# A change to a kernel

A Trainium2 kernel in Tile for eight cores. Each change is traced through the code before it is run; then its result is given, and at the end why.

## The inputs

From the reference program:

~~~python
kernel_name = 'mk_conv_preact_d2_conv_nchw128_c6f1c3'
~~~

The reference program's inputs, by name, type and shape, before any split over the cores:

~~~text
x: bfloat16 [104, 128, 16, 16]
L0_conv_w_in: bfloat16 [384, 128]
L0_conv_b_in: bfloat16 [384]
L0_conv_w_out: bfloat16 [128, 128]
L0_conv_b_out: bfloat16 [128]
L1_conv_w_down: bfloat16 [128, 128, 9]
L1_conv_w_up: bfloat16 [128, 128, 9]
L1_conv_w_right: bfloat16 [128, 128, 9]
L1_conv_w_left: bfloat16 [128, 128, 9]
~~~

## The kernel

This version passes the check below.

~~~python
import math
import concourse.bass as bass
import concourse.tile as tile
from concourse import mybir
from concourse.kernels.custom_comms.operand import get_peer_info
from concourse.libnrt import PhysicalAddress, logical_to_physical_core_id
AF = mybir.ActivationFunctionType
ALU = mybir.AluOpType
F32 = mybir.dt.float32
BF16 = mybir.dt.bfloat16
PSUM = bass.MemoryType.PSUM
ET = mybir.EngineType
NH = 4
DH = 32
L = 256
NT = 21
NO = 13
SHIFT = 82.0
RING = lambda i, j: 2 + 8 * i + j % 8
NODES0 = (
    [RING(0, j) for j in range(4)]
    + [RING(1, j) for j in range(4)]
    + [RING(2, j) for j in range(4)]
    + [0]
    + [RING(0, 4), RING(0, 7), 1, RING(1, 4), RING(1, 7), RING(2, 4), RING(2, 7), RING(2, 6)]
)
def mirror(n):
    if n < 2:
        return 1 - n
    i, j = divmod(n - 2, 8)
    return RING(2 - i, j + 4)
NODES1 = [mirror(n) for n in NODES0]
def neighbours(n):
    if n == 0:
        return [RING(2, j) for j in (0, 2, 4, 6)]
    if n == 1:
        return [RING(0, j) for j in (0, 2, 4, 6)]
    i, j = divmod(n - 2, 8)
    out = [RING(i, j - 1), RING(i, j + 1)]
    if i > 0:
        out.append(RING(i - 1, j))
    if i < 2:
        out.append(RING(i + 1, j))
    if j % 2 == 0 and i == 0:
        out.append(1)
    if j % 2 == 0 and i == 2:
        out.append(0)
    return out
EDGES = [[NODES0.index(m) for m in neighbours(NODES0[t])] for t in range(NO)]
for _t in range(NO):
    assert sorted(NODES1[s] for s in EDGES[_t]) == sorted(neighbours(NODES1[_t]))
GROUPS = [(0, 4), (4, 5), (9, 4)]
BLOCKS = [(0, 4), (4, 4), (13, 3), (16, 2), (8, 5), (18, 3)]
ORDER = [1, 2, 0, 3] + list(range(4, NO))
RANK = {i: k for k, (b, n) in enumerate(BLOCKS) for i in range(b, b + n)}
def input_shard_spec():
    return {"x": (("core_a", "core_b"), None, None, None)}
def runs(first, count):
    out = []
    k = first
    while k < first + count:
        n = 1
        while (
            k + n < first + count
            and NODES0[k + n] == NODES0[k] + n
            and NODES1[k + n] == NODES1[k] + n
        ):
            n += 1
        out.append((k, n, NODES0[k], NODES1[k]))
        k += n
    return out
def physical(logical, arm):
    return PhysicalAddress.from_phys(logical_to_physical_core_id(logical, arm.node_id_4), node_id=arm.node_id_4)
def dma_mask(logical, arm):
    return get_peer_info(physical(logical, arm), physical(logical - logical % 8, arm)).peer_dma_mask
def kernel(tc, ins, outs):
    nc = tc.nc
    x, out = ins["x"], outs[0]
    pid = nc.sync.partition_id()
    half = pid % 2
    with (
        tc.tile_pool(name="const", bufs=1) as cp,
        tc.tile_pool(name="work", bufs=2) as wp,
        tc.tile_pool(name="psum", bufs=1, space=PSUM) as pp,
    ):
        X = cp.tile([128, NT, L], BF16, name="X")
        for b0, bn in BLOCKS:
            for k, n, n0, n1 in runs(b0, bn):
                off = n0 + half * (n1 - n0)
                nc.sync.dma_start(
                    out=X[:, k : k + n, :],
                    in_=x[bass.ds(off, n)].rearrange("n c h w -> c n (h w)"),
                )
        w_in = cp.tile([128, 3, 128], BF16, name="w_in")
        nc.scalar.dma_start(out=w_in[:], in_=ins["L0_conv_w_in"][:, :].rearrange("(g o) c -> o g c", g=3))
        b_in = cp.tile([128, 3, 1], BF16, name="b_in")
        nc.scalar.dma_start(out=b_in[:], in_=ins["L0_conv_b_in"][:].rearrange("(g o u) -> o g u", g=3, u=1))
        w_o = cp.tile([128, 128], BF16, name="w_o")
        nc.gpsimd.dma_start(out=w_o[:], in_=ins["L0_conv_w_out"][:, :])
        b_o = cp.tile([128, 1], BF16, name="b_o")
        nc.gpsimd.dma_start(out=b_o[:], in_=ins["L0_conv_b_out"][:].rearrange("(o u) -> o u", u=1))
        wc = cp.tile([128, 4, 128, 9], BF16, name="wc")
        gmat = cp.tile([128, 32, 4], F32, name="gmat")
        nc.gpsimd.memset(gmat[:], 0.25)
        nc.gpsimd.affine_select(
            out=gmat[:], in_=gmat[:], compare_op=ALU.is_ge, fill=0.0, base=0,
            pattern=[[-4, 32], [0, 4]], channel_multiplier=1,
        )
        nc.gpsimd.affine_select(
            out=gmat[:], in_=gmat[:], compare_op=ALU.is_ge, fill=0.0, base=3,
            pattern=[[4, 32], [0, 4]], channel_multiplier=-1,
        )
        ident = cp.tile([128, 128], BF16, name="ident")
        nc.gpsimd.memset(ident[:], 0.0)
        nc.gpsimd.affine_select(
            out=ident[:], in_=ident[:], compare_op=ALU.not_equal, fill=1.0, base=0,
            pattern=[[-1, 128]], channel_multiplier=1,
        )
        mhalf = cp.tile([128, 5], F32, name="mhalf")
        nc.gpsimd.memset(mhalf[:], -0.5)
        V = cp.tile([128, NT, 2, NH, DH + 1], BF16, name="V")
        nc.gpsimd.memset(V[:, :, :, :, DH : DH + 1], 1.0)
        for p, k in enumerate(("L1_conv_w_down", "L1_conv_w_up", "L1_conv_w_right", "L1_conv_w_left")):
            nc.gpsimd.dma_start(out=wc[:, p], in_=ins[k][:, :, :])
        bq = cp.tile([128, 1], F32, name="bq")
        nc.vector.tensor_copy(bq[:], b_in[:, 0])
        def bank(shape, name, dt=F32, tag="C"):
            return pp.tile(shape, dt, name=name, tag=tag)
        def two_banks(shape, name, dt=F32):
            return pp.tile(shape, dt, name=name, tag="S", bufs=3)
        wt = cp.tile([128, 4, 128], BF16, name="wt")
        ps = two_banks([128, 3, 128], "ps_w", BF16)
        for g in range(3):
            nc.tensor.transpose(ps[:, g], w_in[:, g], ident[:])
        nc.scalar.copy(wt[:, 0:3], ps[:])
        wqT, wkT, wvT, woT = (wt[:, g] for g in range(4))
        bo = cp.tile([128, 1], F32, name="bo")
        def output_weights():
            po = bank([128, 128], "ps_wo", BF16)
            nc.tensor.transpose(po[:], w_o[:], ident[:])
            nc.vector.tensor_copy(wt[:, 3], po[:])
            psb = bank([128, 1], "ps_b")
            nc.tensor.matmul(psb[:], lhsT=woT, rhs=b_in[:, 2], start=True, stop=True)
            nc.vector.tensor_tensor(bo[:], psb[:], b_o[:], op=ALU.add)
        def norm_coeffs(st, n, tag):
            sq = wp.tile([128, n], F32, name="sq_" + tag, tag="sq", bufs=3)
            nc.vector.tensor_tensor(sq[:], st[:, :, 0], st[:, :, 0], op=ALU.mult)
            nc.vector.tensor_tensor(st[:, :, 1], sq[:], st[:, :, 1], op=ALU.add)
            gp = bank([128, n, 2], "gp_" + tag)
            nc.tensor.matmul(gp[:], lhsT=gmat[:].rearrange("p a b -> p (a b)"), rhs=st, start=True, stop=True)
            gm = wp.tile([128, n, 2], F32, name="gm_" + tag, tag="gm", bufs=3)
            nc.vector.tensor_copy(gm[:], gp[:])
            var = wp.tile([128, n], F32, name="var_" + tag, tag="var", bufs=3)
            nc.vector.tensor_tensor(var[:], gm[:, :, 0], gm[:, :, 0], op=ALU.mult)
            nc.vector.scalar_tensor_tensor(
                var[:], in0=gm[:, :, 1], scalar=1e-5, in1=var[:], op0=ALU.add, op1=ALU.subtract
            )
            nc.vector.tensor_scalar(var[:], var[:], 1e-5, None, op0=ALU.max)
            sc = wp.tile([128, n], F32, name="sc_" + tag, tag="sc", bufs=3)
            nc.gpsimd.tensor_tensor(sc[:], var[:], mhalf[:, :n], op=ALU.pow)
            sh = wp.tile([128, n], F32, name="sh_" + tag, tag="sh", bufs=3)
            nc.vector.scalar_tensor_tensor(sh[:], in0=gm[:, :, 0], scalar=-1.0, in1=sc[:], op0=ALU.mult, op1=ALU.mult)
            return sc, sh
        xn = cp.tile([128, NT, L], BF16, name="xn")
        kT = cp.tile([128, NT, L], BF16, name="kT")
        qT = cp.tile([128, NO, L], BF16, name="qT")
        def block_norm(bi):
            b0, bn = BLOCKS[bi]
            st = wp.tile([128, bn, 2], F32, name="st%d" % bi, tag="st", bufs=3)
            for i in range(bn):
                s6 = wp.tile([128, 6], F32, name="s6", tag="s6", bufs=4)
                nc.vector.bn_stats(s6[:], X[:, b0 + i, :])
                nc.vector.bn_aggr(st[:, i], s6[:])
            sc, sh = norm_coeffs(st[:], bn, "b%d" % bi)
            for i in range(bn):
                nc.vector.tensor_scalar(
                    xn[:, b0 + i, :], X[:, b0 + i, :], sc[:, i : i + 1], sh[:, i : i + 1],
                    op0=ALU.mult, op1=ALU.add,
                )
        def project(a, cn, early=False):
            new = two_banks if early else bank
            pk = new([128, cn, L], "pk")
            for u in range(0, cn, 2):
                w = min(2, cn - u)
                nc.tensor.matmul(pk[:, u : u + w], lhsT=wkT, rhs=xn[:, a + u : a + u + w], start=True, stop=True)
            if early:
                nc.scalar.copy(kT[:, a : a + cn], pk[:])
            else:
                nc.vector.tensor_copy(kT[:, a : a + cn], pk[:])
            if a < NO:
                pq = new([128, cn, L], "pq")
                for u in range(0, cn, 2):
                    w = min(2, cn - u)
                    nc.tensor.matmul(pq[:, u : u + w], lhsT=wqT, rhs=xn[:, a + u : a + u + w], start=True, stop=True)
                nc.vector.tensor_scalar(qT[:, a : a + cn], pq[:], bq[:], None, op0=ALU.add)
            pv = new([128, 2 * cn, 128], "pv")
            for u in range(2 * cn):
                nc.tensor.matmul(
                    pv[:, u], lhsT=xn[:, a + u // 2, (u % 2) * 128 : (u % 2) * 128 + 128], rhs=wvT,
                    start=True, stop=True,
                )
            nc.vector.tensor_copy(
                V[:, a : a + cn].rearrange("p n c h d -> p (n c) h d")[:, :, :, 0:DH],
                pv[:].rearrange("p u (h d) -> p u h d", h=NH),
            )
        def block(bi):
            b0, bn = BLOCKS[bi]
            block_norm(bi)
            step = 4 if bi == 0 else 2
            for c0 in range(0, bn, step):
                project(b0 + c0, min(step, bn - c0), early=bi == 0)
        x1 = cp.tile([128, NO, L], BF16, name="x1")
        st2 = cp.tile([128, NO, 2], F32, name="st2")
        rz = cp.tile([128, NO, 2, NH, 1], F32, name="rz")
        inv = 1.0 / math.sqrt(DH)
        exps = []
        def scores(t, s):
            S = [two_banks([128, 2, 2, L], "S") for _ in range(2)]
            for ch in range(2):
                for h in range(NH):
                    r = slice(32 * h, 32 * h + 32)
                    m = nc.tensor.matmul(
                        S[h // 2][:, h % 2, ch], lhsT=kT[r, s, ch * 128 : ch * 128 + 128], rhs=qT[r, t, :],
                        start=True, stop=True,
                    )
            return S
        def attend(t):
            O = pp.tile([128, 2, NH, DH + 1], F32, name="O", tag="O")
            edges = sorted(EDGES[t], key=lambda s: RANK[s])
            first = True
            for s in edges:
                S = scores(t, s)
                for hp in range(2):
                    P = wp.tile([128, 2, 2, L], BF16, name="P", tag="P", bufs=6)
                    nc.scalar.activation(P[:], S[hp][:], AF.Exp, scale=inv, bias=-SHIFT)
                    for ch in range(2):
                        for h in range(2):
                            for qc in range(2):
                                nc.tensor.matmul(
                                    O[:, qc, 2 * hp + h, :],
                                    lhsT=P[:, h, ch, qc * 128 : qc * 128 + 128],
                                    rhs=V[:, s, ch, 2 * hp + h, :],
                                    start=first, stop=s == edges[-1] and ch == 1, skip_group_check=True,
                                )
                                first = False
            nc.vector.reciprocal(rz[:, t], O[:, :, :, DH : DH + 1])
            A = wp.tile([128, 2, NH, DH], BF16, name="A", tag="A")
            nc.vector.tensor_tensor(A[:], O[:, :, :, 0:DH], rz[:, t].to_broadcast([128, 2, NH, DH]), op=ALU.mult)
            pt = bank([128, 2, 128], "pt", BF16, tag="O")
            for qc in range(2):
                nc.tensor.transpose(pt[:, qc], A[:, qc].rearrange("p h d -> p (h d)"), ident[:])
            AT = wp.tile([128, L], BF16, name="AT", tag="AT")
            nc.vector.tensor_copy(AT[:], pt[:].rearrange("p a b -> p (a b)"))
            po = bank([128, L], "po", tag="O")
            nc.tensor.matmul(po[:], lhsT=woT, rhs=AT[:], start=True, stop=True)
            nc.vector.scalar_tensor_tensor(x1[:, t], in0=po[:], scalar=bo[:], in1=X[:, t], op0=ALU.add, op1=ALU.add)
            s6 = wp.tile([128, 6], F32, name="s6b", tag="s6", bufs=4)
            nc.vector.bn_stats(s6[:], x1[:, t])
            nc.vector.bn_aggr(st2[:, t], s6[:])
        wcT = cp.tile([128, 4, 9, 128], BF16, name="wcT")
        def conv_weights(p):
            for k0, kn in ((0, 5), (5, 4)):
                pw = bank([128, kn, 128], "pw", BF16)
                for k in range(kn):
                    nc.tensor.transpose(pw[:, k], wc[:, p, :, k0 + k], ident[:])
                nc.vector.tensor_copy(wcT[:, p, k0 : k0 + kn], pw[:])
        Y = [cp.tile([128, 16, n, 16], BF16, name="Y%d" % g) for g, (_, n) in enumerate(GROUPS)]
        Y2 = [cp.tile([128, 16, n, 16], BF16, name="Y2%d" % g) for g, (_, n) in enumerate(GROUPS)]
        R = [cp.tile([128, n, 16, 16], BF16, name="R%d" % g) for g, (_, n) in enumerate(GROUPS)]
        TAPS = [4, 3, 5, 2, 6, 1, 7, 0, 8]
        def normalize2(g):
            a, n = GROUPS[g]
            sc, sh = norm_coeffs(st2[:, a : a + n], n, "g%d" % g)
            for i in range(n):
                nc.vector.tensor_scalar(
                    Y[g][:, :, i, :], x1[:, a + i].rearrange("p (h w) -> p h w", h=16),
                    sc[:, i : i + 1], sh[:, i : i + 1], op0=ALU.mult, op1=ALU.add,
                )
        def step(new, g, p, prev, cur, dst):
            n = GROUPS[g][1]
            pc = new([128, n, 16], "pc")
            for i, k in enumerate(TAPS):
                d = k - 4
                lo, hi = max(0, -d), min(16, 16 - d)
                nc.tensor.matmul(
                    pc[:, :, lo:hi], lhsT=wcT[:, p, k], rhs=prev[:, :, lo + d : hi + d],
                    start=i == 0, stop=i == 8,
                )
            nc.vector.scalar_tensor_tensor(dst, in0=pc[:], scalar=0.0, in1=cur, op0=ALU.max, op1=ALU.add)
        def conv_step(g, k, new=bank):
            y, y2 = Y[g], Y2[g]
            p, i = k // 15, k % 15 + 1
            r = 15 - i
            if p == 0:
                step(new, g, 0, y[:, i - 1], y[:, i], y[:, i])
            elif p == 1:
                step(new, g, 1, y[:, r + 1], y[:, r], y[:, r])
            elif p == 2:
                if i == 1:
                    nc.vector.tensor_copy(y2[:, 0], y[:, :, :, 0].rearrange("p h n -> p n h"))
                step(new, g, 2, y2[:, i - 1], y[:, :, :, i].rearrange("p h n -> p n h"), y2[:, i])
            else:
                step(new, g, 3, y2[:, r + 1], y2[:, r], y2[:, r])
                if r == 8:
                    residual(nc.gpsimd, g, 8, 8)
                elif r == 4:
                    residual(nc.gpsimd, g, 4, 4)
                elif r == 0:
                    residual(nc.vector, g, 0, 4)
        def residual(eng, g, w0, wn):
            a, n = GROUPS[g]
            eng.tensor_tensor(
                R[g][:, :, :, w0 : w0 + wn],
                x1[:, a : a + n].rearrange("p n (h w) -> p n h w", h=16)[:, :, :, w0 : w0 + wn],
                Y2[g][:, w0 : w0 + wn, :, :].rearrange("p w n h -> p n h w"),
                op=ALU.add,
            )
        block(0)
        block(1)
        block(2)
        output_weights()
        attend(1)
        attend(2)
        block(3)
        attend(0)
        block(4)
        attend(3)
        block(5)
        for p in range(4):
            conv_weights(p)
        normalize2(0)
        for t in range(4, 9):
            attend(t)
        for t in range(9, 13):
            attend(t)
        EARLY = 12
        for k in range(60):
            conv_step(0, k)
        normalize2(1)
        for k in range(EARLY):
            conv_step(1, k)
        normalize2(2)
        for k in range(60):
            if k + EARLY < 60:
                conv_step(1, k + EARLY, two_banks)
            conv_step(2, k, two_banks)
        def store(g, r, src):
            a, n = GROUPS[g]
            for k, m, n0, n1 in runs(a, n):
                o = 26 * (r // 2) + (n0 if r % 2 == 0 else n1)
                nc.sync.dma_start(
                    out=out[o : o + m].rearrange("n c h w -> c n (h w)"), in_=src[:, k - a : k - a + m, :]
                )
        G = [cp.tile([128, 8, n * L], BF16, name="G%d" % g) for g, (_, n) in enumerate(GROUPS)]
        with tc.collective(replica_groups=[list(range(8))], shared_outs=[t[:] for t in G], sems=3) as cc:
            for g, (a, n) in enumerate(GROUPS):
                recv = cc.sems[g]
                for arm in tc.SwitchCoreId([ET.Pool], n=128):
                    rank = arm.logical % 8
                    if rank == 0:
                        masks = [dma_mask(arm.logical + r, arm) for r in range(1, 8)]
                        cc.wait_entry_barrier(synchronizes=[G[g][:]])
                        cc.wait_inc(recv, sum(bin(m).count("1") for m in masks), acquire=[G[g][:]])
                        continue
                    to = physical(arm.logical - rank, arm)
                    cc.remote_dma(
                        G[g][:, rank], R[g][:].rearrange("p n h w -> p (n h w)"),
                        remote_sem=recv, pid=to.pnc, routing_id=to.rid, dma_engine_mask=dma_mask(arm.logical, arm),
                    )
        for g, (a, n) in enumerate(GROUPS):
            store(g, 0, R[g][:].rearrange("p n h w -> p n (h w)"))
        with tc.If(pid == 0):
            for g, (a, n) in enumerate(GROUPS):
                for r in range(1, 8):
                    store(g, r, G[g][:, r].rearrange("p (n l) -> p n l", n=n))
~~~

## The check

Each version is built for the chip and then run in the instruction-level simulator with its race detector on. The run must end, and the outputs must be finite and agree with the reference within bounds. A version can fail by a data race, a semaphore race, a deadlock, NaN or inf, wrong values, a read of memory that it has not written, or a refusal by the build. The simulator fills memory that was never written with NaN and refuses most reads of bytes that still belong to an earlier tile. Tile gives a tile its slot at its first write; tiles of one tag take their slots in the order in which the code first writes them, while other ready work may be reordered; a deadlock over slots is found when the kernel is built. The race detector takes semaphore waits and drains, with what follows from them, as order. Queue order serves between TensorE's matmuls and transposes, except in the row-tile case below; on another engine it does not order a compute instruction's write after an earlier compute instruction's read, whatever the distance. It also counts as data races, when nothing orders them, two engines on one PSUM bank and 32-partition quadrant, reads included; two matmuls from different row tiles of one tiling mode into one bank and quadrant; and two Pool instructions in which different Q7 cores both read or both write the same 16 partitions, the cores being counted from each operand's start partition. A wait on an engine's compute instruction covers its earlier compute instructions. Most reads of SBUF or PSUM bytes last written under another tensor's name are refused, padding included.

## Change 1, to the kernel above

~~~diff
--- before.py
+++ after.py
@@ -50,7 +50,7 @@
 for _t in range(NO):
     assert sorted(NODES1[s] for s in EDGES[_t]) == sorted(neighbours(NODES1[_t]))
 GROUPS = [(0, 4), (4, 5), (9, 4)]
-BLOCKS = [(0, 4), (4, 4), (13, 3), (16, 2), (8, 5), (18, 3)]
+BLOCKS = [(0, 2), (2, 2), (4, 4), (13, 3), (16, 2), (8, 5), (18, 3)]
 ORDER = [1, 2, 0, 3] + list(range(4, NO))
 RANK = {i: k for k, (b, n) in enumerate(BLOCKS) for i in range(b, b + n)}
 def input_shard_spec():
@@ -177,38 +177,28 @@
                     xn[:, b0 + i, :], X[:, b0 + i, :], sc[:, i : i + 1], sh[:, i : i + 1],
                     op0=ALU.mult, op1=ALU.add,
                 )
-        def project(a, cn, early=False):
-            new = two_banks if early else bank
-            pk = new([128, cn, L], "pk")
-            for u in range(0, cn, 2):
-                w = min(2, cn - u)
-                nc.tensor.matmul(pk[:, u : u + w], lhsT=wkT, rhs=xn[:, a + u : a + u + w], start=True, stop=True)
-            if early:
-                nc.scalar.copy(kT[:, a : a + cn], pk[:])
+        def project(kind, a, cn, new=None):
+            p = (new or bank)([128, cn * L], "p" + kind)
+            if kind == "v":
+                p = p[:].rearrange("p (u c) -> p u c", c=128)
+                for u in range(2 * cn):
+                    nc.tensor.matmul(
+                        p[:, u], lhsT=xn[:, a + u // 2, (u % 2) * 128 : (u % 2) * 128 + 128], rhs=wvT,
+                        start=True, stop=True,
+                    )
+                nc.vector.tensor_copy(
+                    V[:, a : a + cn].rearrange("p n c h d -> p (n c) h d")[:, :, :, 0:DH],
+                    p.rearrange("p u (h d) -> p u h d", h=NH),
+                )
+                return
+            w, dst = (wkT, kT) if kind == "k" else (wqT, qT)
+            nc.tensor.matmul(p[:], lhsT=w, rhs=xn[:, a : a + cn], start=True, stop=True)
+            if kind == "k" and new:
+                nc.scalar.copy(dst[:, a : a + cn], p[:])
+            elif kind == "k":
+                nc.vector.tensor_copy(dst[:, a : a + cn], p[:])
             else:
-                nc.vector.tensor_copy(kT[:, a : a + cn], pk[:])
-            if a < NO:
-                pq = new([128, cn, L], "pq")
-                for u in range(0, cn, 2):
-                    w = min(2, cn - u)
-                    nc.tensor.matmul(pq[:, u : u + w], lhsT=wqT, rhs=xn[:, a + u : a + u + w], start=True, stop=True)
-                nc.vector.tensor_scalar(qT[:, a : a + cn], pq[:], bq[:], None, op0=ALU.add)
-            pv = new([128, 2 * cn, 128], "pv")
-            for u in range(2 * cn):
-                nc.tensor.matmul(
-                    pv[:, u], lhsT=xn[:, a + u // 2, (u % 2) * 128 : (u % 2) * 128 + 128], rhs=wvT,
-                    start=True, stop=True,
-                )
-            nc.vector.tensor_copy(
-                V[:, a : a + cn].rearrange("p n c h d -> p (n c) h d")[:, :, :, 0:DH],
-                pv[:].rearrange("p u (h d) -> p u h d", h=NH),
-            )
-        def block(bi):
-            b0, bn = BLOCKS[bi]
-            block_norm(bi)
-            step = 4 if bi == 0 else 2
-            for c0 in range(0, bn, step):
-                project(b0 + c0, min(step, bn - c0), early=bi == 0)
+                nc.vector.tensor_scalar(dst[:, a : a + cn], p[:], bq[:], None, op0=ALU.add)
         x1 = cp.tile([128, NO, L], BF16, name="x1")
         st2 = cp.tile([128, NO, 2], F32, name="st2")
         rz = cp.tile([128, NO, 2, NH, 1], F32, name="rz")
@@ -224,33 +214,33 @@
                         start=True, stop=True,
                     )
             return S
-        def attend(t):
-            O = pp.tile([128, 2, NH, DH + 1], F32, name="O", tag="O")
-            edges = sorted(EDGES[t], key=lambda s: RANK[s])
-            first = True
-            for s in edges:
-                S = scores(t, s)
-                for hp in range(2):
-                    P = wp.tile([128, 2, 2, L], BF16, name="P", tag="P", bufs=6)
-                    nc.scalar.activation(P[:], S[hp][:], AF.Exp, scale=inv, bias=-SHIFT)
-                    for ch in range(2):
-                        for h in range(2):
-                            for qc in range(2):
-                                nc.tensor.matmul(
-                                    O[:, qc, 2 * hp + h, :],
-                                    lhsT=P[:, h, ch, qc * 128 : qc * 128 + 128],
-                                    rhs=V[:, s, ch, 2 * hp + h, :],
-                                    start=first, stop=s == edges[-1] and ch == 1, skip_group_check=True,
-                                )
-                                first = False
+        def exp(S):
+            P = wp.tile([128, 2, 2, L], BF16, name="P", tag="P", bufs=8)
+            nc.scalar.activation(P[:], S[:], AF.Exp, scale=inv, bias=-SHIFT)
+            return P
+        def weigh(O, P, s, hp, first, last):
+            for ch in range(2):
+                for h in range(2):
+                    for qc in range(2):
+                        nc.tensor.matmul(
+                            O[:, qc, 2 * hp + h, :],
+                            lhsT=P[:, h, ch, qc * 128 : qc * 128 + 128],
+                            rhs=V[:, s, ch, 2 * hp + h, :],
+                            start=first and ch + h + qc == 0, stop=last and ch == 1, skip_group_check=True,
+                        )
+        def divide(t, O):
             nc.vector.reciprocal(rz[:, t], O[:, :, :, DH : DH + 1])
             A = wp.tile([128, 2, NH, DH], BF16, name="A", tag="A")
             nc.vector.tensor_tensor(A[:], O[:, :, :, 0:DH], rz[:, t].to_broadcast([128, 2, NH, DH]), op=ALU.mult)
+            return A
+        def flip(A):
             pt = bank([128, 2, 128], "pt", BF16, tag="O")
             for qc in range(2):
                 nc.tensor.transpose(pt[:, qc], A[:, qc].rearrange("p h d -> p (h d)"), ident[:])
             AT = wp.tile([128, L], BF16, name="AT", tag="AT")
             nc.vector.tensor_copy(AT[:], pt[:].rearrange("p a b -> p (a b)"))
+            return AT
+        def output(t, AT):
             po = bank([128, L], "po", tag="O")
             nc.tensor.matmul(po[:], lhsT=woT, rhs=AT[:], start=True, stop=True)
             nc.vector.scalar_tensor_tensor(x1[:, t], in0=po[:], scalar=bo[:], in1=X[:, t], op0=ALU.add, op1=ALU.add)
@@ -258,12 +248,11 @@
             nc.vector.bn_stats(s6[:], x1[:, t])
             nc.vector.bn_aggr(st2[:, t], s6[:])
         wcT = cp.tile([128, 4, 9, 128], BF16, name="wcT")
-        def conv_weights(p):
-            for k0, kn in ((0, 5), (5, 4)):
-                pw = bank([128, kn, 128], "pw", BF16)
-                for k in range(kn):
-                    nc.tensor.transpose(pw[:, k], wc[:, p, :, k0 + k], ident[:])
-                nc.vector.tensor_copy(wcT[:, p, k0 : k0 + kn], pw[:])
+        def conv_weights(p, k0, kn):
+            pw = bank([128, kn, 128], "pw", BF16)
+            for k in range(kn):
+                nc.tensor.transpose(pw[:, k], wc[:, p, :, k0 + k], ident[:])
+            nc.vector.tensor_copy(wcT[:, p, k0 : k0 + kn], pw[:])
         Y = [cp.tile([128, 16, n, 16], BF16, name="Y%d" % g) for g, (_, n) in enumerate(GROUPS)]
         Y2 = [cp.tile([128, 16, n, 16], BF16, name="Y2%d" % g) for g, (_, n) in enumerate(GROUPS)]
         R = [cp.tile([128, n, 16, 16], BF16, name="R%d" % g) for g, (_, n) in enumerate(GROUPS)]
@@ -315,35 +304,206 @@
                 Y2[g][:, w0 : w0 + wn, :, :].rearrange("p w n h -> p n h w"),
                 op=ALU.add,
             )
-        block(0)
-        block(1)
-        block(2)
-        output_weights()
-        attend(1)
-        attend(2)
-        block(3)
-        attend(0)
-        block(4)
-        attend(3)
-        block(5)
-        for p in range(4):
-            conv_weights(p)
-        normalize2(0)
-        for t in range(4, 9):
-            attend(t)
-        for t in range(9, 13):
-            attend(t)
-        EARLY = 12
-        for k in range(60):
-            conv_step(0, k)
-        normalize2(1)
-        for k in range(EARLY):
-            conv_step(1, k)
-        normalize2(2)
-        for k in range(60):
-            if k + EARLY < 60:
-                conv_step(1, k + EARLY, two_banks)
-            conv_step(2, k, two_banks)
+        edges = [(t, s) for t in ORDER for s in sorted(EDGES[t], key=lambda s: RANK[s])]
+        NE = len(edges)
+        def program():
+            HOP = 65
+            TAIL = 158 + HOP
+            DTAIL = 92 + HOP
+            pe = act = dve = 0.0
+            c_free = o_free = 0.0
+            conv_bank = {}
+            exp_end = {}
+            units = {}
+            usable = {}
+            def on_dve(at, ns):
+                nonlocal dve
+                dve = max(dve, at) + ns
+                return dve
+            block_norm(0)
+            block_norm(1)
+            for b in (0, 1):
+                a, n = BLOCKS[b]
+                project("k", a, n, two_banks)
+                project("q", a, n, two_banks)
+                project("v", a, n, two_banks)
+                for i in range(a, a + n):
+                    for kind in "kqv":
+                        usable[kind, i] = 0.0
+            block_norm(2)
+            setup = []
+            def norm(bi):
+                def run():
+                    block_norm(bi)
+                    b0, bn = BLOCKS[bi]
+                    t = on_dve(pe, 600 * bn + 700) + 1300
+                    for i in range(b0, b0 + bn):
+                        usable["x", i] = t
+                    return 60
+                setup.append((None, run))
+            def proj(kinds, a, n):
+                for kind in kinds:
+                    def run(kind=kind):
+                        nonlocal c_free
+                        project(kind, a, n)
+                        ns = 120 * n if kind == "v" else 70 * n
+                        c_free = on_dve(pe + ns + TAIL, 70 + 270 * n) + HOP
+                        for i in range(a, a + n):
+                            usable[kind, i] = c_free + 92
+                        return ns
+                    setup.append((("x", a), run))
+            def weights(p, k0, kn):
+                def run():
+                    nonlocal c_free
+                    conv_weights(p, k0, kn)
+                    c_free = on_dve(pe + 56 * kn + TAIL, 70 + 134 * kn) + HOP
+                    return 56 * kn
+                setup.append((None, run))
+            def wout():
+                nonlocal c_free
+                output_weights()
+                c_free = on_dve(pe + 500, 300) + HOP
+                return 500
+            for i in range(4, 8):
+                usable["x", i] = 0.0
+            proj("kv", 4, 2)
+            proj("kv", 6, 2)
+            norm(3)
+            proj("kv", 13, 2)
+            proj("kv", 15, 1)
+            setup.append((None, wout))
+            norm(4)
+            norm(5)
+            proj("q", 4, 2)
+            proj("q", 6, 2)
+            proj("kv", 16, 2)
+            proj("kv", 8, 2)
+            norm(6)
+            proj("kv", 10, 2)
+            proj("kv", 12, 1)
+            for p in range(4):
+                weights(p, 0, 5)
+                weights(p, 5, 4)
+            proj("q", 8, 2)
+            proj("q", 10, 2)
+            proj("q", 12, 1)
+            proj("kv", 18, 2)
+            proj("kv", 20, 1)
+            nb = 0
+            nav = 0
+            O = A = AT = None
+            o_at = 0.0
+            finishing = None
+            chains = {}
+            x1_at = {}
+            normed = set()
+            done = set()
+            def conv_ns(g):
+                n = GROUPS[g][1]
+                return 9 * max(25.5, n * 13.8 / 1.95 + 2.5)
+            while len(done) < len(GROUPS):
+                options = []
+                tb = deadline = 1e12
+                if nb < NE:
+                    t, s = edges[nb]
+                    ok = ("k", s) in usable and ("q", t) in usable
+                    if ok and 2 * nb + 2 - nav <= 8:
+                        need = [usable["k", s], usable["q", t]] + [exp_end.get(2 * nb - k, 0.0) + HOP for k in (2, 3)]
+                        tb = max(need)
+                        deadline = act - TAIL - 480
+                        def burst():
+                            nonlocal nb, act
+                            S = scores(*edges[nb])
+                            for u in range(2):
+                                act = max(act, pe + 480 + TAIL) + 904
+                                exp_end[2 * nb + u] = act
+                                units[2 * nb + u] = exp(S[u])
+                            nb += 1
+                            return 480
+                        options.append((tb, 0, 480, burst))
+                if nav < 2 * nb and finishing is None:
+                    t, s = edges[nav // 2]
+                    if ("v", s) in usable:
+                        first = nav == 0 or (nav % 2 == 0 and edges[nav // 2 - 1][0] != t)
+                        last = nav % 2 == 1 and (nav // 2 + 1 == NE or edges[nav // 2 + 1][0] != t)
+                        at = max(exp_end[nav] + HOP, usable["v", s], o_free if first else 0.0)
+                        def weighing(first=first, last=last, t=t, s=s):
+                            nonlocal nav, O, A, o_at, finishing
+                            if first:
+                                O = pp.tile([128, 2, NH, DH + 1], F32, name="O", tag="O")
+                            weigh(O, units.pop(nav), s, nav % 2, first, last)
+                            nav += 1
+                            if last:
+                                A = divide(t, O)
+                                on_dve(pe + 224 + TAIL, 75)
+                                o_at = on_dve(dve + 92, 340) + DTAIL
+                                finishing = ("flip", t)
+                            return 224
+                        options.append((at, 2, 224, weighing))
+                if finishing and finishing[0] == "flip":
+                    def flipping():
+                        nonlocal AT, o_at, finishing
+                        AT = flip(A)
+                        o_at = on_dve(pe + 112 + TAIL, 340) + DTAIL
+                        finishing = ("output", finishing[1])
+                        return 112
+                    options.append((o_at, 1, 112, flipping))
+                elif finishing:
+                    def outputting():
+                        nonlocal o_free, finishing
+                        t = finishing[1]
+                        output(t, AT)
+                        o_free = on_dve(pe + 131 + TAIL, 400) + HOP
+                        x1_at[t] = on_dve(dve + 92, 335) + 92 + 75 + 92
+                        finishing = None
+                        return 131
+                    options.append((o_at, 1, 131, outputting))
+                if setup:
+                    need, run = setup[0]
+                    if need is None or need in usable:
+                        options.append((max(c_free, usable[need] if need else 0.0), 3, 250, lambda: setup.pop(0)[1]()))
+                for g, (a, n) in enumerate(GROUPS):
+                    if g not in normed and all(t in x1_at for t in range(a, a + n)) and not setup and (g == 0 or g - 1 in normed):
+                        def gn(g=g, a=a, n=n):
+                            nonlocal c_free
+                            normed.add(g)
+                            normalize2(g)
+                            c_free = on_dve(pe + 300, 80) + HOP
+                            chains[g] = [0, on_dve(dve + 1900, 260 * n) + DTAIL]
+                            return 30
+                        options.append((max(c_free, max(x1_at[t] for t in range(a, a + n)) + 400), 1, 30, gn))
+                for g in list(chains):
+                    k, at = chains[g]
+                    over = nb == NE
+                    first_live = min(chains)
+                    bankat = conv_bank.get(g, 0.0) if over else c_free
+                    if not over and (g != first_live and False):
+                        continue
+                    def conv(g=g, over=over):
+                        nonlocal c_free
+                        k = chains[g][0]
+                        conv_step(g, k, two_banks if over else bank)
+                        ns = conv_ns(g)
+                        end = on_dve(pe + ns + TAIL, 70 + 17 * GROUPS[g][1])
+                        if not over:
+                            c_free = end + HOP
+                        chains[g] = [k + 1, end + DTAIL]
+                        if k == 59:
+                            del chains[g]
+                            done.add(g)
+                        return ns
+                    options.append((max(at, bankat), 4 + g, conv_ns(g), conv))
+                def allowed(o):
+                    return o[1] == 0 or max(pe, o[0]) + o[2] <= max(tb, deadline) + 20
+                fit = [o for o in options if allowed(o)]
+                if not fit:
+                    fit = [o for o in options if o[1] == 0]
+                start = min(max(pe, o[0]) for o in fit)
+                best = min((o for o in fit if max(pe, o[0]) <= start + 1), key=lambda o: o[1])
+                pe = max(pe, best[0])
+                pe += best[3]()
+        with tc.manual_schedule(engines={ET.PE}):
+            program()
         def store(g, r, src):
             a, n = GROUPS[g]
             for k, m, n0, n1 in runs(a, n):
~~~

### Trace

1. The hunks in order.
 - `BLOCKS` splits the first block into (0,2) and (2,2), so `RANK` and the block numbers change.
 - `project` takes one kind and writes a flat `[128, cn * L]` tile in tag C or S. `block` disappears.
 - `attend` becomes `exp`, `weigh`, `divide`, `flip` and `output`. P goes from 6 to 8 buffers; tags S and O stay.
 - `conv_weights` makes one half per call (tag C).
 - The straight-line calls, `output_weights()` among them, become `program()`. It picks the next PE piece from estimated times under `tc.manual_schedule(engines={ET.PE})`. `output_weights()` now sits in `wout`, inside the `setup` list.

2. PSUM space. S is `[128, 2, 2, L]` F32, 4 KiB or two banks, times three slots: six banks. C and O take one each, eight in all. A flat projection tile has at most 512 F32, 2 KiB, so it fits C and S. Each matmul has 512 columns at most, within the bank limit that the Trainium skill gives. The flat output faces a `[128, cn, L]` operand with equal element counts; no printed line shows a builder check on rank, so nothing is concluded from it.

3. Can P and S slots lock up? A burst needs `2 * nb + 2 - nav <= 8`. Unit i therefore takes the slot of unit i-8, whose `weigh` already stands earlier in PE order. S unit i needs the exp of unit i-3, already emitted. These close.

4. Can O lock up? `weigh` runs only while `finishing is None`, so O, `pt`, `po` and the next O are first written in that order, each after the former's reader is emitted. This closes too.

5. `weigh` start flag: `first and ch + h + qc == 0` sets it once per O tile, with hp = 0, because `first` demands an even `nav`. That matches the old `first` variable. It closes.

6. Who writes the operands of `output`? It reads `woT`, which is `wt[:, 3]`, and `bo`. The setup copy fills only `wt[:, 0:3]`. Both missing values come from `output_weights()`, reached only through `wout`. The setup order is k4, v4, k6, v6, norm(3), k13, v13, k15, v15, wout. The option for `outputting` tests only `finishing`, not that `wout` has run. Question: can output(1) be picked first? The picker is deterministic, so it can be run by hand.

7. Edges. `EDGES[1]` holds 0, 2, 5 and `EDGES[2]` holds 1, 3, 6, 15. With `ORDER` starting 1, 2, the list begins (1,0), (1,2), (1,5), (2,1), (2,3), (2,6), (2,15). Constants: TAIL 223, DTAIL 157.

8. First trips.
 - Burst 0 at 65: exps end at 1672 and 2576, pe 545.
 - k4 at 545: c_free 1583. v4 at 1583: dve 2656, c_free 2721, pe 1823.
 - Burst 1 at 1823: exps end at 3480 and 4384, pe 2303.
 - Weigh 0 at 2303, weigh 1 at 2641, k6 at 2865: dve 3838, c_free 3903.
 - Burst 2 at 3545: exps end at 5288 and 6192, pe 4025.

9. Middle trips.
 - Weigh 2 at 4025, v6 at 4249 (dve 5322, c_free 5387), weigh 3 at 4489.
 - Burst 3 at 5353: exps end at 7096 and 8000, pe 5833.
 - Weigh 4 at 5833. norm(3) at 6057: dve 6057 + 2500 = 8557, so x13 to x15 are usable at 9857.
 - Weigh 5 at 6257 is the last unit of t = 1. `divide` gives dve 8632, then 9064, so o_at is 9221 and `finishing` is ("flip", 1).

10. Deciding trips.
 - Burst 4 at 7161: exps end at 8904 and 9808.
 - Burst 5, edge (2,6), comes next: tb 8969, limit 9125. The flip at 9221 misses it, so burst 5 runs at 8969 and pe is 9449.
 - Edge (2,15) needs ("k", 15), still unset. There is no burst option, so tb and deadline stay 1e12 and every option is allowed.
 - Flip is picked at 9449: dve 10124, o_at 10281, pe 9561.
 - k13 can start at 9857, before 10281, and is picked: dve 10830, c_free 10895, pe 9997.
 - Now output stands at 10281 and v13 at 10895. Output(1) wins by more than 600.
 - v13, k15, v15 and `wout` are still in `setup`.

11. Is the margin a rounding matter? No. Before `wout`, v13, k15 and v15 must each wait for `c_free` from the one before, so `wout` lies thousands of units later, while output is due at 10281.

12. Consequence. `output(1, AT)` issues `nc.tensor.matmul(po[:], lhsT=woT, ...)` when nothing in program order has written `wt[:, 3]`. It also reads `scalar=bo[:]`, a tile whose first access is now this read. Tile derives dependencies from traced order, so the later write becomes a write after this read and cannot serve it. `manual_schedule` also keeps the PE order emitted. The bytes are unwritten.

13. Remaining places. Every `proj` need ("x", a) follows its norm in the list: 13 after norm(3), 16 and 8 after norm(4) and norm(5), 18 after norm(6). Convolutions start only once `setup` is empty, so `wcT` is complete. These close.

14. Weighing. The read in step 12 is certain, since the picker uses only constants. It could surface as NaN in x1, but the nearer description is a read of never-written memory: `wt[:, 3]` by the matmul and `bo`, which has had no first write. The shape question of step 2 is only possible. The forecast is a failure by reading unwritten memory.

Verdict before the run: it reads memory that it has not written, or goes out of bounds (chance of passing: 4 in 100).

### Result

The version read memory that it had not written, or went out of bounds.

~~~text
concourse.bass_interp.WorkerFailure: Worker process crashed during simulation: 1 (exit code 1), 2 (exit code 1), 3 (exit code 1), 4 (exit code 1), 5 (exit code 1), 6 (exit code 1), 7 (exit code 1), 8 (exit code 1)
Worker 1 raised RuntimeError: Attempt to read data for sbuf tensor wt_147 (id: 17) accessed memory that's uninitialized
(The other workers' errors are in this exception's `raised`, and on stderr.)
~~~

## Trying a fix

Steps 6, 10 and 12 found this fault. The message's `wt_147` (id 17) is `wt`, whose slice `wt[:, 3]` is `woT`. Workers 1 to 8 all crashed. The cure must keep `outputting` out of the options until `wout` has run, whatever the estimates.

~~~diff
--- before.py
+++ after.py
@@ -364,4 +364,5 @@
                 output_weights()
                 c_free = on_dve(pe + 500, 300) + HOP
+                usable["wo", 0] = c_free
                 return 500
             for i in range(4, 8):
@@ -449,5 +450,5 @@
                         return 112
                     options.append((o_at, 1, 112, flipping))
-                elif finishing:
+                elif finishing and ("wo", 0) in usable:
                     def outputting():
                         nonlocal o_free, finishing
@@ -458,5 +459,5 @@
                         finishing = None
                         return 131
-                    options.append((o_at, 1, 131, outputting))
+                    options.append((max(o_at, usable["wo", 0]), 1, 131, outputting))
                 if setup:
                     need, run = setup[0]
~~~

`wt[:, 3]` and `bo` are now written in program order before any `output`. While output(1) is held, weighing stops and bursts end at eight open units, but `setup` always offers its next piece, so `wout` is reached and the option list never empties. The C and O slots keep their order. Remaining risks are a fault hidden behind the first, such as the missing `stop` on hp = 0 units, or a slot deadlock in the new order; both look small. Chance of passing: 85 in 100.

The patched version passed the check.

The pass confirms that withholding `outputting` until `wout` has run removes the read of unwritten bytes and leaves no second fault in this check; the patched version was not run on a chip. It cures the fault and keeps the change. What it gives up is weighing while output(1) waits. Moving `wout` earlier in `setup` was another place. The `max(o_at, usable["wo", 0])` hunk, an estimate only, was not tested alone.

## Why change 1 failed

A readiness test must cover every producer of the piece's operands that nothing else places ahead of it, for Tile orders a read only after writes traced before it. Before the change, `output_weights()` stood ahead of `attend(1)`, so `woT` and `bo` were written first whatever the estimates. On a chip the matmul would take whatever bytes lay there, so output(1) could be wrong too (not run).

The trace in hindsight. Steps 6 and 10 decided it, and their picks and times hold on a recount, as does the lag of step 11: without output(1) in between, `wout` could start at 13479 at the earliest.

The runs settle the doubt of step 2 about the flat `p[:]` against `xn[:, a : a + cn]`: the build accepted it, and the patched version keeps it. Step 12 also named `bo`; the message reports only `wt`, whose matmul comes first, and the patched version orders both.

To carry over. When straight-line calls become a scheduler that picks ready pieces, check that every producer of each piece's operands, including one-time setup such as `output_weights()`, is either emitted before the picker starts or covered by the piece's readiness test. Where neither holds, run the picker by hand until the first consumer is chosen.
